# Windowed attention, 5x5 depthwise convolution and quantised 3x3 convolutions, with normalisations

A Trainium2 kernel in Tile, and a series of changes to it. Each change is traced through the code, then its result is given.

For each image the kernel walks nine overlapping bands of 16 rows. `attention(t)` runs on nine windows of a band, while `beside(t)` interleaves the first normalisation of the next band, the projection and `p0` work of the preceding band, and depthwise-convolution steps popped from `todo`. Each entry of `units` names an image and a range of 16-row groups. `conv_steps(n)` loads padded rows of `y2_d`, multiplies on PE into `ps_m`, copies the result to `cv`, writes statistics into column `n` of `st0`, and queues stores to `cv_d` that `run` and `flush` issue on SP one step later. After the bands, `bn_aggr` reduces `st0`, and the remaining loops read `cv_d` block by block for the pointwise convolution and then run the two 3x3 convolutions. PE, Activation, DVE and SP keep the order of the code inside the `tc.manual_schedule` region of the fast pass, and tile dependencies supply the waits between engines.

## The inputs

The reference program's inputs, by name, type and shape:

~~~text
x: float32 [4, 128, 128, 128]
L0_conv_ln1_g: float32 [128]
L0_conv_ln1_b: float32 [128]
L0_conv_w_qkv: float32 [128, 384]
L0_conv_w_out: float32 [128, 128]
L0_conv_b_out: float32 [128]
L0_conv_ln2_g: float32 [128]
L0_conv_ln2_b: float32 [128]
L0_conv_w_p0: float32 [128, 256]
L0_conv_b_p0: float32 [256]
L0_conv_dw_k: float32 [256, 1, 5, 5]
L0_conv_bn_g: float32 [256]
L0_conv_bn_b: float32 [256]
L0_conv_w_p2: float32 [256, 128]
L0_conv_b_p2: float32 [128]
L1_conv_w1: float32 [128, 128, 3, 3]
L1_conv_w2: float32 [128, 128, 3, 3]
L1_conv_gamma1: float32 [128]
L1_conv_beta1: float32 [128]
L1_conv_gamma2: float32 [128]
L1_conv_beta2: float32 [128]
~~~

## The kernel

This version passes the check below. Parts that the changes do not touch are left out, as marked.

~~~python
from contextlib import ExitStack, nullcontext
import concourse.bass as bass
import concourse.tile as tile
from concourse import bass_isa, mybir
from concourse.masks import make_identity
from concourse._compat import with_exitstack
F32 = mybir.dt.float32
F8 = mybir.dt.float8e4
AF = mybir.ActivationFunctionType
ALU = mybir.AluOpType
AX = mybir.AxisListType
P = 128
HEADS = 4
HD = P // HEADS
RS = 16
STEP = RS - 2
NR = (P - RS) // STEP + 1
NT = RS * RS
RB = 4
LB = 8
NBLK = P // RB
QW = P + 2
LN_EPS = 1e-5
BN_EPS = 1e-5
ROUND = 12582912.0
N_TAPS = 25
MAX_SCORE = 64.0
GR = 16
CW = P // 2
KD = 2 * (GR + 4)
NCK = 8
def row_chunks(start, stop, n=RB):
    return [(r, min(n, stop - r)) for r in range(start, stop, n)]
# ... lines 34 to 61 left out
):
    nc = tc.nc
    B = x.shape[0]
    PSUM = bass.MemoryType.PSUM
    tag = "s" if safe else "f"
    const = ctx.enter_context(tc.tile_pool(name=f"const_{tag}", bufs=1))
    dram = ctx.enter_context(
        tc.tile_pool(name=f"dram_{tag}", bufs=1, space=bass.MemoryType.DRAM)
    )
    xf_d = [dram.tile([P, P * P], F32, name=f"xf_d{b}") for b in range(B)]
    y2_d = [dram.tile([P + 4, 2, 2 * P, CW], F32, name=f"y2_d{b}") for b in range(B)]
    cv_d = [dram.tile([P // GR, 2 * P, GR * P], F32, name=f"cv_d{b}") for b in range(B)]
    dw_d = dram.tile([2 * NCK, KD, 3, 16 * 32], F32, name="dw_d")
    pad_d = dram.tile([2 * GR + 3, 7, 2 * P], F32, name="pad_d")
    band_d = dram.tile([32, 3, KD, 2 * P], F32, name="band_d")
    c1_d = [dram.tile([P, P * P], F32, name=f"c1_d{b}") for b in range(B - 1)]
    id_d = [dram.tile([P, P * P], F32, name=f"id_d{b}") for b in range(B)]
    def vector(v, name):
        n = v.shape[0] // P
        t = const.tile([P, n], F32, name=name)
        nc.sync.dma_start(out=t, in_=v.rearrange("(h p) -> p h", p=P))
        return t
    nc.scalar.preload_act_table_set("natural_log_exp_and_others")
    ident = const.tile([P, P], F32, name="ident")
    make_identity(nc, ident)
    ones = const.tile([P, HD], F32, name="ones")
    nc.vector.memset(ones, 1.0)
    eps_t = const.tile([P, 1], F32, name="eps_t")
    nc.vector.memset(eps_t, LN_EPS)
    mhalf = const.tile([P, 2], F32, name="mhalf")
    nc.vector.memset(mhalf, -0.5)
    wqkv = const.tile([P, 3 * P], F32, name="wqkv")
    nc.sync.dma_start(out=wqkv, in_=w_qkv)
    g1, b1 = vector(ln1_g, "g1"), vector(ln1_b, "b1")
    wo = const.tile([P, P], F32, name="wo")
    nc.sync.dma_start(out=wo, in_=w_out)
    bo = vector(b_out, "bo")
    g2, b2 = vector(ln2_g, "g2"), vector(ln2_b, "b2")
    wp0 = const.tile([P, 2, P], F32, name="wp0")
    nc.sync.dma_start(out=wp0, in_=w_p0.rearrange("p (h m) -> p h m", h=2))
    bp0 = vector(b_p0, "bp0")
    with (
        tc.tile_pool(name=f"prep_{tag}", bufs=1) as prep,
        tc.tile_pool(name=f"ps_p_{tag}", bufs=1, space=PSUM) as ps_p,
    ):
        center = prep.tile([P, P], F32, name="center")
        nc.vector.tensor_scalar(center, ident, -1.0 / P, None, ALU.add)
        nc.vector.tensor_scalar(wqkv[:, :P], wqkv[:, :P], float(HD) ** -0.5, None, ALU.mult)
        pb = ps_p.tile([P, 8], F32, name="pb")
        qb = const.tile([P, 1], F32, name="qb")
        nc.tensor.matmul(pb[:, 0:1], wqkv[:, :P], b1, start=True, stop=True)
        nc.vector.tensor_copy(qb, pb[:, 0:1])
        bv = prep.tile([P, 1], F32, name="bv")
        nc.tensor.matmul(pb[:, 1:2], wqkv[:, 2 * P :], b1, start=True, stop=True)
        nc.vector.tensor_copy(bv, pb[:, 1:2])
        nc.tensor.matmul(pb[:, 2:3], wo, bv, start=True, stop=True)
        nc.vector.tensor_tensor(bo, pb[:, 2:3], bo, ALU.add)
        for h in range(2):
            nc.tensor.matmul(pb[:, 3 + h : 4 + h], wp0[:, h, :], b2, start=True, stop=True)
        nc.vector.tensor_tensor(bp0, pb[:, 3:5], bp0, ALU.add)
        nc.vector.tensor_scalar(wqkv, wqkv, g1, None, ALU.mult)
        nc.vector.tensor_scalar(wp0, wp0, g2, None, ALU.mult)
        for w in (wqkv, wp0.rearrange("p h m -> p (h m)")):
            n = w.shape[1]
            pw = ps_p.tile([P, 3 * P], F32, name="pw")
            nc.tensor.matmul(pw[:, :n], center, w, start=True, stop=True)
            nc.vector.tensor_copy(w, pw[:, :n])
    quad = const.tile([P, HEADS], F32, name="quad")
    nc.vector.tensor_reduce(quad, ident.rearrange("p (q d) -> p q d", d=32), AX.X, ALU.add)
    bands = [(b, i) for b in range(B) for i in range(NR)]
    units = [(b, 0, P // GR) for b in range(B - 1)] + [(B - 1, g, P // GR // 2) for g in (0, P // GR // 2)]
    st0 = const.tile([P, NCK, 2, 4, len(units), 6], F32, name="st0")
    with ExitStack() as actx:
        pool = lambda name, bufs, **k: actx.enter_context(
            tc.tile_pool(name=f"{name}_{tag}", bufs=bufs, **k)
        )
        xp, rp, yp, op = pool("xp", 3), pool("rp", 2), pool("yp", 2), pool("op", 2)
        y2p, up, cp = pool("y2p", 1), pool("up", 3), pool("cp", 2)
        work, dev, xnp, xfp = pool("work", 1), pool("dev", 2), pool("xnp", 3), pool("xfp", 1)
        att, attn_t = pool("att", 2 if safe else 4), pool("attn_t", 2 if safe else 3)
        rowp = pool("rowp", 4, space=bass.MemoryType.DRAM)
        small, sums = pool("small", 6), pool("sums", 1)
        ps_s, ps_o, ps_m = (pool(n, k, space=PSUM) for n, k in (("ps_s", 1), ("ps_o", 1), ("ps_m", 3)))
        y2t = [[y2p.tile([P, RB, 2, CW], F32, name=f"y2_{h}{n}") for n in range(2)] for h in range(2)]
        stores = []
        xb, xr, yr, qs, kr, ob = {}, {}, {}, {}, {}, {}
        def scratch(n):
            return up.tile([P, 32 * CW], F32, name="u")[:, :n]
        def band_matrices():
            held = {}
            def zeros():
                zero = scratch(2 * 2 * 2 * CW)
                nc.gpsimd.memset(zero, 0.0)
                held["taps"] = taps = scratch(2 * P)[:N_TAPS]
                nc.sync.dma_start(out=taps, in_=dw_k.rearrange("c o i j -> (o i j) c"))
                n = (2 * GR + 3) * 7 * 2 * P // P
                nc.sync.dma_start(
                    out=pad_d.rearrange("y x c -> (y x c)").rearrange("(p n) -> p n", p=P),
                    in_=zero[:, :n],
                )
                held["zero"] = zero
            def edges(b):
                for d in (y2_d[b][0:2], y2_d[b][P + 2 :]):
                    nc.sync.dma_start(
                        out=d.rearrange("r e c x -> (r e c x)").rearrange("(p n) -> p n", p=P),
                        in_=held["zero"],
                    )
            def padded_taps():
                for dy in range(5):
                    nc.sync.dma_start(
                        out=pad_d[GR - 1 + dy, 1:6, :], in_=held["taps"][5 * dy : 5 * dy + 5, :]
                    )
            def by_outputs(ro):
                for eo in range(2):
                    nc.sync.dma_start(
                        out=band_d[2 * ro + eo].rearrange("s (r e) c -> s r (e c)", e=2),
                        in_=bass.AP(
                            pad_d.tensor,
                            pad_d[GR - 1 - ro, 1 - eo, 0:1].offset,
                            [[4 * P, 3], [7 * 2 * P, GR + 4], [1, 4 * P]],
                        ),
                    )
            def load(c, s):
                by_m = scratch(32 * 64)[:KD].rearrange("p (m c) -> p m c", m=32)
                nc.sync.dma_start(
                    out=by_m, in_=band_d[:, s, :, c : c + 64].rearrange("m p c -> p m c")
                )
                held[c, s] = by_m
            def turn(c, s):
                by_c = scratch(32 * 64)[:KD]
                copy = nc.scalar.copy if s % 2 else nc.vector.tensor_copy
                copy(by_c.rearrange("p (c m) -> p m c", m=32), held.pop((c, s)))
                nc.sync.dma_start(
                    out=dw_d[c // 16 : (c + 64) // 16, :, s, :].rearrange("k p n -> p k n"),
                    in_=by_c.rearrange("p (k n) -> p k n", n=16 * 32),
                )
            def several(*steps):
                def run_all():
                    for s in steps:
                        s()
                return run_all
            each = lambda f, args: [lambda a=a: f(*a) for a in args]
            pieces = [(c, s) for c in range(0, 2 * P, 64) for s in range(3)]
            steps = [several(zeros, *each(edges, [(b,) for b in range(B)])), padded_taps]
            for n in range(0, GR, 2):
                steps.append(several(*each(by_outputs, [(ro,) for ro in range(n, n + 2)])))
            steps += [lambda: None]
            for n in range(0, len(pieces) + 2, 2):
                steps.append(
# ... lines 211 to 213 left out
        def quantised(n, w):
            q = const.tile([P, 9, P], F8, name=f"wq{n}")
            ks = const.tile([P, 1], F32, name=f"kscale{n}")
            wq.append(q)
            kscale.append(ks)
            held = {}
            def load():
                held["w"] = scratch(9 * P)
                nc.sync.dma_start(out=held["w"], in_=w)
            def largest():
                am = small.tile([P, 1], F32, name="am")
                nc.vector.tensor_reduce(am, held["w"], AX.X, ALU.max, apply_absolute_value=True)
                held["alpha"] = small.tile([P, 1], F32, name="alpha")
                nc.gpsimd.partition_all_reduce(held["alpha"], am, P, bass_isa.ReduceOp.max)
            def scales():
                alpha = held["alpha"]
                nc.vector.tensor_scalar(alpha, alpha, 1e-12, None, ALU.add)
                nc.vector.tensor_scalar(ks, alpha, 1.0 / 105.0, None, ALU.mult)
                held["ra"] = small.tile([P, 1], F32, name="ra")
                nc.vector.reciprocal(held["ra"], alpha)
            def clip():
                nc.vector.tensor_scalar(held["w"], held["w"], held["ra"], 1.0, ALU.mult, ALU.min)
            def widen():
                nc.vector.tensor_scalar(held["w"], held["w"], -1.0, 7.0, ALU.max, ALU.mult)
            def to_int():
                nc.vector.tensor_scalar(held["w"], held["w"], ROUND, None, ALU.add)
            def to_f8():
                nc.vector.tensor_scalar(
                    q.rearrange("p t o -> p (t o)"), held["w"], ROUND, None, ALU.subtract, saturate=False
                )
            def clip_all():
                scales()
                clip()
            return [load, largest, clip_all, widen, to_int, to_f8]
        def normalise(src, n):
            held = {}
            w = n // 4
            def squares():
                held["sq"] = sq = work.tile([P, LB * P], F32, name="sq")
                nc.scalar.activation(sq[:, :n], src(), AF.Square)
            def variance():
                ps = ps_m.tile([P, 2, 256], F32, name="pm")
# ... lines 256 to 261 left out
                held["rstd"] = rstd = dev.tile([P, 256], F32, name="rstd")
# ... lines 263 to 268 left out
            def deviation():
                rstd = held.pop("rstd")[:, :w]
                nc.scalar.activation(rstd, rstd, AF.Ln, bias=eps_t)
                nc.scalar.activation(rstd, rstd, AF.Exp, scale=-0.5)
                held["row"] = row = rowp.tile([4, 256], F32, name="row")
                nc.scalar.dma_start(out=row[:, :w], in_=rstd[0:P:32, :])
            def spread():
                row = held.pop("row")
                held["xn"] = xn = xnp.tile([P, LB * P], F32, name="xn")
                nc.sync.dma_start(
                    out=xn[:, :n].rearrange("p (q w) -> p q w", q=4),
                    in_=bass.AP(row.tensor, row.offset, [[0, P], [256, 4], [1, w]]),
                )
            def scaled():
                xn = held.pop("xn")
                halves = [xn[:, hh * n // 2 : (hh + 1) * n // 2] for hh in range(2)]
                for hh, t in enumerate(halves):
                    nc.vector.tensor_tensor(t, t, src()[:, hh * n // 2 : (hh + 1) * n // 2], ALU.mult)
                return halves
            return squares, variance, deviation, spread, scaled
        def store(out, in_):
            stores.append((out, in_))
        def flush(n):
            for out, in_ in stores[:n]:
                nc.sync.dma_start(out=out, in_=in_)
            del stores[:n]
        def rows_of(t, r, n):
            return t[:, r : r + n, :].rearrange("p r c -> p (r c)")
        def windows(a, n):
            a = a[:, : n * P]
            return bass.AP(a.tensor, a.offset, [a.ap[0], [STEP, NR], [P, n], [1, RS]])
        def load_rows(pool, name, t, r, n):
            b, i = bands[t]
            xt = pool.tile([P, LB * P], F32, name=name)
            nc.sync.dma_start(
                out=xt[:, : n * P].rearrange("p (r c) -> p r c", c=P),
                in_=x[b, :, i * STEP + r : i * STEP + r + n, :],
            )
            return xt
        def row_blocks(t):
            return row_chunks(0 if bands[t][1] == 0 else 2, RS, LB)
        def load_ahead(t, n):
            if t + 1 < len(bands):
                nxt = row_blocks(t + 1)[n]
                xb[t + 1, nxt[0]] = load_rows(xp, "xt", t + 1, *nxt)
        def ln1_begin(t):
            b, i = bands[t]
            qs[t] = yp.tile([P, RS, P], F32, name="q")
            if i:
                nc.gpsimd.tensor_copy(rows_of(qs[t], 0, 2), rows_of(qs[t - 1], RS - 2, 2))
            for held, name in ((yr, "yr"), (kr, "kr")):
                held[t] = yp.tile([P, NR, RS, RS], F32, name=name)
                if i:
                    nc.gpsimd.tensor_copy(
                        held[t][:, :, 0:2, :], held[t - 1][:, :, RS - 2 :, :]
                    )
        def ln1_chunks(t):
            chunks = []
            for at, (r, n) in enumerate(row_blocks(t)):
                held = {}
                squares, variance, deviation, spread, scaled = normalise(lambda r=r, n=n: xb[t, r][:, : n * P], n * P)
                def second(r=r, n=n, at=at, held=held, scaled=scaled):
                    held["xn"] = scaled()
                    load_ahead(t, at)
                    for hh in range(2):
                        nc.gpsimd.tensor_copy(
                            yr[t][:, :, r + hh * n // 2 : r + (hh + 1) * n // 2, :],
                            windows(held["xn"][hh], n // 2),
                        )
                def project(m, hh, r=r, n=n // 2, held=held):
                    r = r + hh * n
                    pm = ps_m.tile([P, 512], F32, name="pm")
# ... lines 341 to 353 left out
                )
            return chunks
        def post_begin(t):
            b, i = bands[t]
            rows = RS if i == NR - 1 else STEP
            o = ob[t]
            if i:
                nc.gpsimd.tensor_tensor(o[:, 0:2, :], o[:, 0:2, :], ob[t - 1][:, RS - 2 :, :], ALU.add)
                nc.gpsimd.tensor_scalar(o[:, 0:2, :], o[:, 0:2, :], 0.5, 1.0, ALU.mult, ALU.mult)
            seam = o[:, :rows, STEP : STEP * NR].rearrange("p r (j c) -> p r j c", c=STEP)[:, :, :, 0:2]
            nc.gpsimd.tensor_scalar(seam, seam, 0.5, 1.0, ALU.mult, ALU.mult)
        def finished(t):
            return row_chunks(0, RS if bands[t][1] == NR - 1 else STEP, LB)
        def fetch(t, n):
            xr[t, n] = load_rows(rp, "xr", t, *finished(t)[n])
        def post_chunks(t):
            b, i = bands[t]
            chunks = []
            for at, (r, n) in enumerate(finished(t)):
                held = {}
                squares, variance, deviation, spread, scaled = normalise(
                    lambda n=n, held=held: held["xf"][:, : n * P], n * P
                )
                def project(hh, r=r, n=n, at=at, held=held):
                    if hh == 0:
                        held["xf"] = xfp.tile([P, LB * P], F32, name="xf")
                    px = slice(hh * n // 2 * P, (hh + 1) * n // 2 * P)
                    pm = ps_m.tile([P, 512], F32, name="pm")
                    po = pm[:, : n // 2 * P]
                    nc.tensor.matmul(po, wo, rows_of(ob[t], r + hh * n // 2, n // 2), start=True, stop=True)
                    nc.vector.scalar_tensor_tensor(
                        held["xf"][:, px], po, bo, xr[t, at][:, px], ALU.add, ALU.add
                    )
                    if hh:
# ... lines 388 to 391 left out
                def second(held=held, scaled=scaled):
                    held["xn"] = scaled()
                def p0(h, hh, r=r, n=n // 2, held=held):
                    row = i * STEP + r + hh * n
                    pm = ps_m.tile([P, 512], F32, name="pm")
                    nc.tensor.matmul(
                        pm[:, : n * P], wp0[:, h, :], held["xn"][hh], start=True, stop=True
                    )
                    y = y2t[h].pop(0)
                    y2t[h].append(y)
                    nc.scalar.activation(
# ... lines 403 to 408 left out
                            "r e p x -> p (r e) x"
                        ),
                        y[:, :n].rearrange("p r e x -> p (r e) x"),
                    )
                chunks.append(
                    [lambda p=project: p(0), lambda p=project: p(1), squares, variance, deviation, spread, second]
                    + [lambda p=p0, h=h, hh=hh: p(h, hh) for hh in range(2) for h in range(2)]
                )
            return chunks
        def conv_steps(n):
            b, g0, ng = units[n]
            nc_ = 32 // ng
            tiles = [(k, jj, c) for k in range(NCK) for jj in range(2) for c in range(0, 8, nc_)]
            steps, U, W = [], {}, {}
            def load(at):
                k, jj, c = tiles[at]
                if c == 0:
                    W[k, jj] = up.tile([P, 3, 8, 32], F32, name="w")
                ut = up.tile([P, 32 * CW], F32, name="u").rearrange(
                    "p (g c x) -> p g c x", g=ng, c=nc_
                )
                U[at] = ut
                for half in range(2):
                    ch = 32 * k + 16 * half + 8 * jj + c
                    if c == 0:
                        nc.sync.dma_start(
                            out=W[k, jj][64 * half : 64 * half + KD].rearrange("p s c m -> p s (c m)"),
                            in_=dw_d[2 * k + half, :, :, 256 * jj : 256 * jj + 256],
                        )
                    for a, z in ((0, GR), (GR, GR + 4)):
                        nc.sync.dma_start(
                            out=ut[64 * half + 2 * a : 64 * half + 2 * z].rearrange(
                                "p g c x -> p g (c x)"
                            ),
                            in_=bass.AP(
                                y2_d[b].tensor,
                                y2_d[b][GR * g0 + a, 0, ch, 0:1].offset,
                                [[2 * P * CW, 2 * (z - a)], [GR * 2 * 2 * P * CW, ng], [1, nc_ * CW]],
                            ),
                        )
            def products(at):
                k, jj, c0 = tiles[at]
                ut, wt = U.pop(at), W[k, jj]
                nj = nc_ // 4
                pc = [ps_m.tile([P, nj, ng, CW], F32, name="pm") for _ in range(2)]
                for j in range(nj):
                    for s, (a, z) in ((1, (0, CW)), (0, (1, CW)), (2, (0, CW - 1))):
                        for half in range(2):
                            hs = slice(64 * half, 64 * half + KD)
                            for q in range(4):
                                c = 4 * j + q
                                nc.tensor.matmul(
                                    pc[half][32 * q : 32 * q + 32, j, :, a:z],
                                    wt[hs, s, c0 + c, :], ut[hs, :, c, a + s - 1 : z + s - 1],
                                    start=(s == 1), stop=(s == 2),
                                )
                for half in range(2):
                    cv = cp.tile([P, nj, ng, CW], F32, name=f"c{half}")
                    nc.scalar.copy(
                        cv.rearrange("p j g x -> p (j g x)"), pc[half].rearrange("p j g x -> p (j g x)")
                    )
                    for j in range(nj):
                        nc.vector.bn_stats(
                            st0[:, k, half, 2 * jj + c0 // 4 + j, n, :], cv[:, j].rearrange("p g x -> p (g x)")
                        )
                        ch = 32 * k + 16 * half + 8 * jj + c0 + 4 * j
                        store(
                            bass.AP(
                                cv_d[b].tensor,
                                cv_d[b][g0, ch, 0:1].offset,
                                [[CW, P], [2 * P * GR * P, ng], [1, CW]],
                            ),
                            cv[:, j],
                        )
            def begin():
                load(0)
                load(1)
            steps.append(begin)
            for at in range(len(tiles)):
                def one(at=at):
                    if at + 2 < len(tiles):
                        load(at + 2)
                    products(at)
                steps.append(one)
            return steps
        def attention(t):
            b, i = bands[t]
            S = {}
            def begin():
                ob[t] = op.tile([P, RS, P], F32, name="ob")
            def queries(j, hs, r=0, n=RS):
                return qs[t][hs, r : r + n, j * STEP : j * STEP + RS]
            def region(src, j):
                return src[t][:, j].rearrange("p r c -> p (r c)")
            def values_in(j):
                pv = ps_m.tile([P, 2, P], F32, name="pm")
                for c in range(2):
                    nc.tensor.matmul(
                        pv[:, c, :], region(yr, j)[:, c * P : (c + 1) * P], wqkv[:, 2 * P :], start=True, stop=True
                    )
                v = attn_t.tile([P, 2, P], F32, name="v")
                nc.scalar.copy(v, pv)
                S["v", j] = v
            def scores(j):
                sc = [ps_s.tile([P, 2, 2, NT], F32, name=f"sc{p}") for p in range(2)]
# ... lines 514 to 522 left out
                for p in range(2):
                    pt = att.tile([P, 2, 2, NT], F32, name="pt")
                    nc.scalar.activation(pt, sc[p], AF.Exp)
                    S["pt", j].append(pt)
            def halves(j):
                S["sm", j] = []
                for p in range(2):
                    sm = sums.tile([P, 2, NT], F32, name=f"sm{p}")
                    pt = S["pt", j][p]
                    add = nc.vector.tensor_tensor if p else nc.gpsimd.tensor_tensor
                    add(sm, pt[:, :, 0, :], pt[:, :, 1, :], ALU.add)
                    S["sm", j].append(sm)
            def scores_safe(j):
                S["pt", j] = [att.tile([P, 2, 2, NT], F32, name="pt") for p in range(2)]
                qt = attn_t.tile([P, NT], F32, name="rd")
# ... lines 538 to 540 left out
                for h in range(HEADS):
                    hs = slice(h * HD, (h + 1) * HD)
                    sc = ps_s.tile([P, 2, 2, NT], F32, name=f"sc{h % 2}")
# ... lines 544 to 549 left out
                    nmax = small.tile([P, 2], F32, name="nmax")
                    nc.vector.tensor_reduce(nmax, sc[:, 0], AX.X, ALU.max, negate=True)
                    pr = attn_t.tile([P, 2, NT], F32, name="pr")
                    den = small.tile([P, 2], F32, name="den")
# ... lines 554 to 569 left out
            def values(j):
                pt, v = S.pop(("pt", j)), S.pop(("v", j))
                po = ps_o.tile([P, 2, NT], F32, name="po")
                for kc in range(2):
# ... lines 574 to 579 left out
                if not safe:
                    sm = S.pop(("sm", j))
                    for h in range(HEADS):
                        hs = slice(h * HD, (h + 1) * HD)
# ... lines 584 to 586 left out
                o, po_ = ob[t], po[:, 0, :].rearrange("p (r c) -> p r c", c=RS)
                new = o[:, :, j * STEP + 2 if j else 0 : j * STEP + RS]
                part = attn_t.tile([P, RS, 2], F32, name="part")
                if safe:
                    nc.vector.tensor_copy(new, po_[:, :, 2 if j else 0 :])
                    if j:
                        nc.vector.tensor_copy(part, po_[:, :, 0:2])
                else:
                    rd = sums.tile([P, NT], F32, name="rd")
                    nc.vector.reciprocal(rd, po[:, 1, :])
                    rd_ = rd.rearrange("p (r c) -> p r c", c=RS)
                    nc.vector.tensor_tensor(new, po_[:, :, 2 if j else 0 :], rd_[:, :, 2 if j else 0 :], ALU.mult)
                    if j:
                        nc.vector.tensor_tensor(part, po_[:, :, 0:2], rd_[:, :, 0:2], ALU.mult)
# ... lines 601 to 604 left out
            if safe:
                return scores_safe, lambda j: None, values_in, values
            return scores, halves, values_in, values
        def beside(t):
            one = ln1_chunks(t + 1) if t + 1 < T else []
            two = post_chunks(t - 1) if t else []
            if t >= 2:
                b, i = bands[t - 2]
                if i == NR - 1 and b < B - 1:
                    todo.extend(conv_steps(b))
                    share[0] = -(-len(todo) // (NR if b < B - 2 else 5))
                elif b == B - 1 and i == 4:
                    todo.extend(conv_steps(B - 1))
                    share[0] = -(-len(todo) // 3)
            conv = [todo.pop(0) for _ in range(min(share[0], len(todo)))]
            a1, a2 = one if one else ([None] * 9,) * 2
            b1, b2 = two if two else ([None] * 11,) * 2
            if t == T:
                return [lambda: fetch(t - 1, 1), *b1, *b2, *conv]
            c = [[] for _ in range(NR)]
            for j in sorted((0, 3, 5, 7, 1, 2, 8, 4, 6)[: len(conv)]):
                c[j] = [conv.pop(0)]
            x1 = lambda: fetch(t, 0)
            x2 = (lambda: fetch(t - 1, 1)) if t else None
            return [
                ([], [x2, a1[0], *c[0]], []),
                ([a1[1]], [b1[0], b1[1], *c[1]], [a1[2], b1[2]]),
                ([b1[3]], [a1[3], *c[2]], [b1[4], a2[0]]),
                ([a2[1]], [b1[5], *c[3]], [a1[4], a2[2]]),
                ([], [b1[6], a2[3], a1[5], a1[6], *c[4]], [b2[0], b2[1], b2[2]]),
                ([b2[3]], [a1[7], a1[8], *c[5]], [b2[4], a2[4], b1[7], b1[8]]),
                ([], [b2[5], b1[9], b1[10], *c[6]], [a2[5], a2[6]]),
                ([], [b2[6], x1, a2[7], a2[8]], c[7]),
                ([], [b2[7], b2[8], *c[8]], [b2[9], b2[10]]),
            ]
        def run(steps):
            for s in steps:
                if s:
                    n = len(stores)
                    s()
                    flush(n)
        T = len(bands)
        todo, share = [], [3]
        wq, kscale = [], []
        for pair in zip(quantised(0, w1), quantised(1, w2)):
            todo.append(lambda pair=pair: [s() for s in pair])
        todo += band_matrices()
        for blk in row_blocks(0):
            xb[0, blk[0]] = load_rows(xp, "xt", 0, *blk)
        bng, bnb = vector(bn_g, "bng"), vector(bn_b, "bnb")
        wp2 = const.tile([P, 2, P], F32, name="wp2")
        nc.sync.dma_start(out=wp2, in_=w_p2.rearrange("(h p) m -> p h m", p=P))
        bp2 = vector(b_p2, "bp2")
        ga1, be1 = vector(gamma1, "ga1"), vector(beta1, "be1")
        ga2, be2 = vector(gamma2, "ga2"), vector(beta2, "be2")
        MANUAL = {
            mybir.EngineType.PE, mybir.EngineType.Activation, mybir.EngineType.DVE, mybir.EngineType.SP
        }
        with nullcontext() if safe else tc.manual_schedule(engines=MANUAL):
            ln1_begin(0)
            for steps in zip(*ln1_chunks(0)):
                run(steps)
            last = None
            for t in range(T):
                flush(len(stores))
                scores, halves, values_in, values = attention(t)
                if t + 1 < T:
                    ln1_begin(t + 1)
                for j, side in enumerate(beside(t)):
                    scores(j)
                    if last:
                        last()
                    run(side[0])
                    halves(j)
                    if j == 0 and t:
                        post_begin(t - 1)
                    run(side[1])
                    values_in(j)
                    run(side[2])
                    last = lambda j=j, values=values: values(j)
            last()
            post_begin(T - 1)
            flush(len(stores))
            run(beside(T))
            flush(len(stores))
            run(todo + conv_steps(len(units) - 1))
            flush(len(stores))
    def batchnorm(stats, n, gamma, beta, ks, name):
        mv = const.tile([P, n, 2], F32, name=f"mv{name}")
        for h in range(n):
            nc.vector.bn_aggr(mv[:, h, :], stats[h].rearrange("p c s -> p (c s)"))
        return affine(mv[:, :, 0], mv[:, :, 1], n, gamma, beta, ks, name)
    def affine(mean, var, n, gamma, beta, ks, name):
        rs = const.tile([P, n], F32, name=f"rs{name}")
        if ks is None:
            nc.vector.tensor_scalar(rs, var, BN_EPS, None, ALU.add)
        else:
            nc.vector.tensor_scalar(rs, var, ks, None, ALU.mult)
            nc.vector.tensor_scalar(rs, rs, ks, BN_EPS, ALU.mult, ALU.add)
        nc.gpsimd.tensor_tensor(rs, rs, mhalf[:, :n], ALU.pow)
        scale = const.tile([P, n], F32, name=f"scale{name}")
        nc.vector.tensor_tensor(scale, rs, gamma, ALU.mult)
        if ks is not None:
            nc.vector.tensor_scalar(scale, scale, ks, None, ALU.mult)
        shift = const.tile([P, n], F32, name=f"shift{name}")
        nc.vector.tensor_tensor(shift, mean, scale, ALU.mult)
        nc.vector.tensor_tensor(shift, beta, shift, ALU.subtract)
        return scale, shift
    mv0 = const.tile([P, 2, 2], F32, name="mv0")
    with (
        tc.tile_pool(name=f"bn0_{tag}", bufs=1) as bn0,
        tc.tile_pool(name=f"ps_q_{tag}", bufs=1, space=PSUM) as ps_q,
    ):
        nk = NCK * 2 * 4
        mv = bn0.tile([P, 2, nk], F32, name="mvp")
        flat = st0.rearrange("p k a j n s -> p (k a j) (n s)")
        for k in range(nk):
            nc.vector.bn_aggr(mv[:, :, k], flat[:, k, :])
        sq = bn0.tile([P, nk], F32, name="sqp")
        nc.vector.tensor_tensor(sq, mv[:, 0, :], mv[:, 0, :], ALU.mult)
        nc.vector.tensor_tensor(mv[:, 1, :], mv[:, 1, :], sq, ALU.add)
        all1 = bn0.tile([P, 1], F32, name="all1")
        nc.vector.memset(all1, 1.0 / 32)
        pq = ps_q.tile([P, 2, 2], F32, name="pq")
        for m in range(2):
            ex = bn0.tile([P, nk, 4], F32, name=f"ex{m}")
            for q in range(4):
                nc.vector.tensor_scalar(ex[:, :, q], mv[:, m, :], quad[:, q : q + 1], None, ALU.mult)
            for h in range(2):
                nc.tensor.matmul(
# ... lines 735 to 739 left out
        sq0 = bn0.tile([P, 2], F32, name="sq0")
        nc.vector.tensor_tensor(sq0, mv0[:, 0, :], mv0[:, 0, :], ALU.mult)
        nc.vector.tensor_tensor(mv0[:, 1, :], mv0[:, 1, :], sq0, ALU.subtract)
    sc0, sh0 = affine(mv0[:, 0, :], mv0[:, 1, :], 2, bng, bnb, None, "0")
    if not safe:
        with (
            tc.tile_pool(name="prep2", bufs=1) as prep,
            tc.tile_pool(name="ps_p2", bufs=1, space=PSUM) as ps_p,
        ):
            sq = prep.tile([P, 2 * P], F32, name="sq")
            nc.vector.tensor_tensor(sq, wqkv[:, : 2 * P], wqkv[:, : 2 * P], ALU.mult)
            all1 = prep.tile([P, P], F32, name="all1")
            nc.vector.memset(all1, 1.0)
            pn = ps_p.tile([P, 2 * P], F32, name="pn")
            nc.tensor.matmul(pn, all1, sq, start=True, stop=True)
            norm = prep.tile([P, 2 * HEADS], F32, name="norm")
# ... lines 756 to 758 left out
            mask = prep.tile([P, HEADS], F32, name="mask")
# ... lines 760 to 762 left out
            qb2 = prep.tile([P, 1], F32, name="qb2")
            nc.vector.tensor_tensor(qb2, qb, qb, ALU.mult)
            nc.vector.tensor_scalar(mask, mask, qb2, None, ALU.mult)
            pq = ps_p.tile([P, HEADS], F32, name="pq")
            nc.tensor.matmul(pq, all1, mask, start=True, stop=True)
            bound = prep.tile([P, HEADS], F32, name="bound")
# ... lines 769 to 771 left out
            top = prep.tile([P, 1], F32, name="top")
# ... lines 773 to 776 left out
    st1 = const.tile([P, B * NBLK, 6], F32, name="st1")
    st2 = const.tile([P, B * NBLK, 6], F32, name="st2")
    q1p = ctx.enter_context(tc.tile_pool(name="q1p", bufs=1))
    ps_c = ctx.enter_context(tc.tile_pool(name="ps_c", bufs=4, space=PSUM))
    def padded(pool, name):
        q = pool.tile([P, QW, QW], F8, name=name)
        nc.gpsimd.memset(q[:, 0, :], 0.0)
        nc.gpsimd.memset(q[:, QW - 1, :], 0.0)
        nc.gpsimd.memset(q[:, 1 : QW - 1, 0:1], 0.0)
        nc.gpsimd.memset(q[:, 1 : QW - 1, QW - 1 :], 0.0)
        return q
    def conv3x3(q, w, k):
        pc = ps_c.tile([P, RB, P], F32, name="pc")
        for t in range(9):
            dy, dx = divmod(t, 3)
            nc.tensor.matmul(
                pc, w[:, t, :], q[:, k * RB + dy : k * RB + dy + RB, dx : dx + P],
                start=(t == 0), stop=(t == 8),
            )
        return pc
    def stats_of(st, n, pc):
        nc.vector.bn_stats(st[:, n, :], pc.rearrange("p r c -> p (r c)"))
    blocks = [(b, k) for b in range(B) for k in range(NBLK)]
    c1_s = q1p.tile([P, P * P], F32, name="c1_s")
    q1 = [padded(q1p, f"q1_{b}") for b in range(B)]
    with (
        tc.tile_pool(name="ld", bufs=3) as ld,
        tc.tile_pool(name="bw", bufs=2) as bw,
        tc.tile_pool(name="ps_b", bufs=2, space=PSUM) as ps_b,
    ):
        loaded = {}
        def load(n):
            b, k = blocks[n]
            px = slice(k * RB * P, (k + 1) * RB * P)
            cv = ld.tile([P, 2, RB * P], F32, name="cv")
            nc.sync.dma_start(
                out=cv,
                in_=cv_d[b][k // 4].rearrange("(h p) n -> p h n", p=P)[
                    :, :, k % 4 * RB * P : (k % 4 + 1) * RB * P
                ],
            )
            xf = ld.tile([P, RB * P], F32, name="xfl")
            nc.sync.dma_start(out=xf, in_=xf_d[b][:, px])
            loaded[n] = cv, xf
        def first_conv(n):
            b, k = blocks[n]
            px = slice(k * RB * P, (k + 1) * RB * P)
            pc = conv3x3(q1[b], wq[0], k)
            stats_of(st1, n, pc)
            o = bw.tile([P, RB * P], F32, name="c1") if b < B - 1 else c1_s[:, px]
            nc.scalar.copy(o, pc.rearrange("p r c -> p (r c)"))
            if b < B - 1:
                nc.sync.dma_start(out=c1_d[b][:, px], in_=o)
        load(0)
        load(1)
        for n, (b, k) in enumerate(blocks):
# ... lines 833 to 835 left out
            ge = bw.tile([P, 2, RB * P], F32, name="ge")
# ... lines 837 to 843 left out
            pb = ps_b.tile([P, RB * P], F32, name="pb")
            for h in range(2):
                nc.tensor.matmul(pb, wp2[:, h, :], ge[:, h, :], start=(h == 0), stop=(h == 1))
            y = ld.tile([P, RB * P], F32, name="y")
            nc.vector.scalar_tensor_tensor(y, pb, bp2, xf, ALU.add, ALU.add)
            nc.sync.dma_start(out=id_d[b][:, k * RB * P : (k + 1) * RB * P], in_=y)
            a = bw.tile([P, RB * P], F32, name="a")
# ... lines 851 to 864 left out
    ew = ctx.enter_context(tc.tile_pool(name="ew", bufs=3))
    firsts = {}
    def second_conv(n):
        b, k = blocks[n]
        pc = conv3x3(q2[b], wq[1], k)
        stats_of(st2, n, pc)
        if b == B - 1:
            nc.scalar.copy(
                c1_s[:, k * RB * P : (k + 1) * RB * P], pc.rearrange("p r c -> p (r c)")
            )
    def load_first(n):
        b, k = blocks[n]
        px = slice(k * RB * P, (k + 1) * RB * P)
        if b == B - 1:
            firsts[n] = c1_s[:, px]
            return
        firsts[n] = ew.tile([P, RB * P], F32, name="c1l")
        nc.sync.dma_start(out=firsts[n], in_=c1_d[b][:, px])
    load_first(0)
    load_first(1)
    for n, (b, k) in enumerate(blocks):
        if n + 2 < len(blocks):
            load_first(n + 2)
        a = ew.tile([P, RB * P], F32, name="a")
# ... lines 889 to 900 left out
    def load_id(n):
        b, k = blocks[n]
        t = ew.tile([P, RB * P], F32, name="idt")
        nc.sync.dma_start(out=t, in_=id_d[b][:, k * RB * P : (k + 1) * RB * P])
        idt[n] = t
# ... lines 906 to 908 left out
    for at, n in enumerate(order):
# ... lines 910 to 916 left out
        z = ew.tile([P, RB * P], F32, name="z")
# ... lines 918 to 922 left out
def conv_seq_kernel(tc: tile.TileContext, *args: bass.AP):
    nc = tc.nc
    with tc.tile_pool(name="flag", bufs=1) as fp:
        flag = fp.tile([1, 1], mybir.dt.int32, name="flag")
        layers(tc, False, flag, *args)
        large = nc.values_load(flag[0:1, 0:1])
        with tc.If(large > 0):
            layers(tc, True, flag, *args)
_INS = [
# ... lines 932 to 936 left out
def kernel(**inputs):
# ... lines 938 to 944 left out
    for name in _INS:
# ... lines 946 to 951 left out
        args.append(nc.dram_tensor(f"in_{name}_dram", a.shape, _mybir.dt.from_np(a.dtype), kind="ExternalInput").ap())
    args.append(nc.dram_tensor("out_0_dram", tuple(inputs["x"].shape), _mybir.dt.float32, kind="ExternalOutput").ap())
# ... lines 954 to 958 left out
~~~

## The check

Each version is built for the chip and then run in the instruction-level simulator with its race detector on. The run must end, and the outputs must be finite and agree with the reference within bounds. A version can fail by a data race (a PSUM bank conflict among them), a semaphore race, a deadlock, NaN or inf, wrong values, a read of memory that it has not written, or a refusal by the build. The simulator fills memory that was never written with NaN and refuses most reads of bytes that still belong to an earlier tile. Tile gives a tile its slot at its first write; tiles of one tag take their slots in the order in which the code first writes them, while other ready work may be reordered; a deadlock over slots is found when the kernel is built.

## Change 1, to the kernel above

This one passes the check and is taken as given; a later change starts from it.

~~~diff
--- before.py
+++ after.py
@@ -415,9 +415,15 @@
                     + [lambda p=p0, h=h, hh=hh: p(h, hh) for hh in range(2) for h in range(2)]
                 )
             return chunks
-        def conv_steps(n):
+        def weights(wt, k, jj):
+            for half in range(2):
+                nc.sync.dma_start(
+                    out=wt[64 * half : 64 * half + KD].rearrange("p s c m -> p s (c m)"),
+                    in_=dw_d[2 * k + half, :, :, 256 * jj : 256 * jj + 256],
+                )
+        def conv_steps(n, up=up, cp=cp, ahead=2, all_w=None):
             b, g0, ng = units[n]
-            nc_ = 32 // ng
+            nc_ = min(8, 32 // ng)
             tiles = [(k, jj, c) for k in range(NCK) for jj in range(2) for c in range(0, 8, nc_)]
             steps, U, W = [], {}, {}
             def load(at):
~~~

## Change 2, on top of change 1

~~~diff
--- before.py
+++ after.py
@@ -129,19 +129,22 @@
     quad = const.tile([P, HEADS], F32, name="quad")
     nc.vector.tensor_reduce(quad, ident.rearrange("p (q d) -> p q d", d=32), AX.X, ALU.add)
     bands = [(b, i) for b in range(B) for i in range(NR)]
-    units = [(b, 0, P // GR) for b in range(B - 1)] + [(B - 1, g, P // GR // 2) for g in (0, P // GR // 2)]
+    units = [(b, 0, P // GR) for b in range(B - 1)] + [(B - 1, g, n) for g, n in ((0, 4), (4, 2), (6, 2))]
     st0 = const.tile([P, NCK, 2, 4, len(units), 6], F32, name="st0")
     with ExitStack() as actx:
         pool = lambda name, bufs, **k: actx.enter_context(
             tc.tile_pool(name=f"{name}_{tag}", bufs=bufs, **k)
         )
-        xp, rp, yp, op = pool("xp", 3), pool("rp", 2), pool("yp", 2), pool("op", 2)
+        rp, op = pool("rp", 2), pool("op", 2)
         y2p, up, cp = pool("y2p", 1), pool("up", 3), pool("cp", 2)
         work, dev, xnp, xfp = pool("work", 1), pool("dev", 2), pool("xnp", 3), pool("xfp", 1)
+        rowp = pool("rowp", 4, space=bass.MemoryType.DRAM)
+        small = pool("small", 6)
+        ps_s, ps_o, ps_m = (pool(n, k, space=PSUM) for n, k in (("ps_s", 1), ("ps_o", 1), ("ps_m", 3)))
+        bctx = actx.enter_context(ExitStack())
+        pool = lambda name, bufs: bctx.enter_context(tc.tile_pool(name=f"{name}_{tag}", bufs=bufs))
+        xp, yp, sums = pool("xp", 3), pool("yp", 2), pool("sums", 1)
         att, attn_t = pool("att", 2 if safe else 4), pool("attn_t", 2 if safe else 3)
-        rowp = pool("rowp", 4, space=bass.MemoryType.DRAM)
-        small, sums = pool("small", 6), pool("sums", 1)
-        ps_s, ps_o, ps_m = (pool(n, k, space=PSUM) for n, k in (("ps_s", 1), ("ps_o", 1), ("ps_m", 3)))
         y2t = [[y2p.tile([P, RB, 2, CW], F32, name=f"y2_{h}{n}") for n in range(2)] for h in range(2)]
         stores = []
         xb, xr, yr, qs, kr, ob = {}, {}, {}, {}, {}, {}
@@ -428,19 +431,17 @@
             steps, U, W = [], {}, {}
             def load(at):
                 k, jj, c = tiles[at]
-                if c == 0:
+                if all_w:
+                    W[k, jj] = all_w[k, jj]
+                elif c == 0:
                     W[k, jj] = up.tile([P, 3, 8, 32], F32, name="w")
-                ut = up.tile([P, 32 * CW], F32, name="u").rearrange(
+                    weights(W[k, jj], k, jj)
+                ut = up.tile([P, 32 * CW], F32, name="u")[:, : ng * nc_ * CW].rearrange(
                     "p (g c x) -> p g c x", g=ng, c=nc_
                 )
                 U[at] = ut
                 for half in range(2):
                     ch = 32 * k + 16 * half + 8 * jj + c
-                    if c == 0:
-                        nc.sync.dma_start(
-                            out=W[k, jj][64 * half : 64 * half + KD].rearrange("p s c m -> p s (c m)"),
-                            in_=dw_d[2 * k + half, :, :, 256 * jj : 256 * jj + 256],
-                        )
                     for a, z in ((0, GR), (GR, GR + 4)):
                         nc.sync.dma_start(
                             out=ut[64 * half + 2 * a : 64 * half + 2 * z].rearrange(
@@ -487,13 +488,13 @@
                             cv[:, j],
                         )
             def begin():
-                load(0)
-                load(1)
+                for at in range(ahead):
+                    load(at)
             steps.append(begin)
             for at in range(len(tiles)):
                 def one(at=at):
-                    if at + 2 < len(tiles):
-                        load(at + 2)
+                    if at + ahead < len(tiles):
+                        load(at + ahead)
                     products(at)
                 steps.append(one)
             return steps
@@ -621,12 +622,19 @@
                     share[0] = -(-len(todo) // (NR if b < B - 2 else 5))
                 elif b == B - 1 and i == 4:
                     todo.extend(conv_steps(B - 1))
-                    share[0] = -(-len(todo) // 3)
+                    share[0] = NR
+                elif b == B - 1 and i == 6:
+                    todo.extend(conv_steps(B))
             conv = [todo.pop(0) for _ in range(min(share[0], len(todo)))]
             a1, a2 = one if one else ([None] * 9,) * 2
             b1, b2 = two if two else ([None] * 11,) * 2
             if t == T:
-                return [lambda: fetch(t - 1, 1), *b1, *b2, *conv]
+                c = conv[:8] + [None] * (8 - len(conv[:8]))
+                todo[:0] = conv[8:]
+                return [
+                    *b1[:4], c[0], b1[4], c[1], c[2], b1[5], c[3], b1[6], *b2[:4], b1[7], b1[8], b2[4],
+                    b1[9], b1[10], c[4], b2[5], c[5], c[6], b2[6], c[7], *b2[7:],
+                ]
             c = [[] for _ in range(NR)]
             for j in sorted((0, 3, 5, 7, 1, 2, 8, 4, 6)[: len(conv)]):
                 c[j] = [conv.pop(0)]
@@ -691,9 +699,19 @@
             last()
             post_begin(T - 1)
             flush(len(stores))
-            run(beside(T))
+            fetch(T - 1, 1)
+            bctx.close()
+            wall = actx.enter_context(tc.tile_pool(name=f"wall_{tag}", bufs=1))
+            tail = actx.enter_context(tc.tile_pool(name=f"tail_{tag}", bufs=4))
+            all_w = {}
+            for n, s in enumerate(beside(T)):
+                if n < 2 * NCK:
+                    k = divmod(n, 2)
+                    all_w[k] = wall.tile([P, 3, 8, 32], F32, name=f"w{n}")
+                    weights(all_w[k], *k)
+                run([s])
             flush(len(stores))
-            run(todo + conv_steps(len(units) - 1))
+            run(todo + conv_steps(len(units) - 1, tail, tail, 4, all_w))
             flush(len(stores))
     def batchnorm(stats, n, gamma, beta, ks, name):
         mv = const.tile([P, n, 2], F32, name=f"mv{name}")
~~~

The change splits the last image's second unit in two, closes the attention pools before the tail, and runs the final unit from `tail` with weights held in `all_w`. Two things are to be checked: whether `load(at + ahead)` can get its `u` slot in the four-buffer `tail` without a circular wait, and whether the `y2_d` rows read by `conv_steps(B)` are written when it is queued.

`begin` fills the four `u` slots of `tail` with `load(0)` to `load(3)`. Step `at` issues `load(at + ahead)` before `products(at)`, so tile `at + 4` waits on SP for the matmuls that read tile `at`. Those matmuls stand on PE, and the Trainium skill ("Trainium Architecture — The Big Picture") gives every engine its own instruction stream. They need `u` tile `at` and `all_w`, which SP issued earlier, and `pm` slots, which earlier copies to `cv` free; the 30 entries of `beside(T)` cover all 16 weight tiles. `cv` of `products(at)` reuses the slot of `products(at - 4)`, whose stores are flushed after step `at - 3`, ahead of `load(at + 2)`. No wait closes a circle.

`units[B]` is `(B - 1, 4, 2)`. Its loads touch `y2_d` rows 64 to 99, which are image rows 62 to 97. The branch `i == 6` is taken at `t = T - 1`; `post_chunks` of band 6 ran one trip earlier and ends at row 6·14 + 13 = 97. `flush(len(stores))` opens the trip, ahead of every load. Of the 17 queued steps, nine run there and eight through `c`.

Verdict: it passes the check.

Result: the version passed the check.

## Change 3, on top of change 2

~~~diff
--- before.py
+++ after.py
@@ -622,9 +622,7 @@
                     share[0] = -(-len(todo) // (NR if b < B - 2 else 5))
                 elif b == B - 1 and i == 4:
                     todo.extend(conv_steps(B - 1))
-                    share[0] = NR
-                elif b == B - 1 and i == 6:
-                    todo.extend(conv_steps(B))
+                    share[0] = -(-len(todo) // 3)
             conv = [todo.pop(0) for _ in range(min(share[0], len(todo)))]
             a1, a2 = one if one else ([None] * 9,) * 2
             b1, b2 = two if two else ([None] * 11,) * 2
~~~

The change removes the branch that queues `conv_steps(B)` at band 6 and sets `share[0]` to a third of `todo` at band 4. Two things are to be checked: whether the list built from `c` in `beside(T)` is well formed for the number of steps left in `conv`, and whether every entry of `units` has its `st0` column and `cv_d` groups written before they are read.

`conv_steps(B - 1)` has 17 steps: `begin` and 16 tiles. `share[0]` becomes 6, so trips T - 3, T - 2 and T - 1 take 6, 6 and 5. At `t == T` `conv` is empty, `c` is eight times `None`, and the list still has 11 + 11 + 8 = 30 entries. `run` skips `None`, and the loop over them loads all 16 weight tiles. This place holds.

`units` has B + 2 entries. `beside` queues `conv_steps(b)` for `b < B - 1` and `conv_steps(B - 1)`; the closing call is `conv_steps(len(units) - 1)`, which is B + 1. No call has `n` equal to B, the entry `(B - 1, 4, 2)`. `products` writes `st0` only at its own `n`, so column B is never written. `flat` joins `n` and `s`, and `nc.vector.bn_aggr(mv[:, :, k], flat[:, k, :])` reads every column, column B included, from `k` = 0 on.

Groups 4 and 5 of `cv_d[B - 1]` are unwritten too, but `load` reads them only from block 16 of the last image, far later in the code.

Verdict: it reads memory that it has not written, or goes out of bounds.

Result: the version read memory that it had not written, or went out of bounds.

~~~text
RuntimeError: Attempt to read data for sbuf tensor st0_149 (id: 24) accessed memory that's partially uninitialized
~~~

## Change 4, on top of change 2

~~~diff
--- before.py
+++ after.py
@@ -629,12 +629,7 @@
             a1, a2 = one if one else ([None] * 9,) * 2
             b1, b2 = two if two else ([None] * 11,) * 2
             if t == T:
-                c = conv[:8] + [None] * (8 - len(conv[:8]))
-                todo[:0] = conv[8:]
-                return [
-                    *b1[:4], c[0], b1[4], c[1], c[2], b1[5], c[3], b1[6], *b2[:4], b1[7], b1[8], b2[4],
-                    b1[9], b1[10], c[4], b2[5], c[5], c[6], b2[6], c[7], *b2[7:],
-                ]
+                return [lambda: fetch(t - 1, 1), *b1, *b2, *conv]
             c = [[] for _ in range(NR)]
             for j in sorted((0, 3, 5, 7, 1, 2, 8, 4, 6)[: len(conv)]):
                 c[j] = [conv.pop(0)]
@@ -699,19 +694,9 @@
             last()
             post_begin(T - 1)
             flush(len(stores))
-            fetch(T - 1, 1)
-            bctx.close()
-            wall = actx.enter_context(tc.tile_pool(name=f"wall_{tag}", bufs=1))
-            tail = actx.enter_context(tc.tile_pool(name=f"tail_{tag}", bufs=4))
-            all_w = {}
-            for n, s in enumerate(beside(T)):
-                if n < 2 * NCK:
-                    k = divmod(n, 2)
-                    all_w[k] = wall.tile([P, 3, 8, 32], F32, name=f"w{n}")
-                    weights(all_w[k], *k)
-                run([s])
+            run(beside(T))
             flush(len(stores))
-            run(todo + conv_steps(len(units) - 1, tail, tail, 4, all_w))
+            run(todo + conv_steps(len(units) - 1))
             flush(len(stores))
     def batchnorm(stats, n, gamma, beta, ks, name):
         mv = const.tile([P, n, 2], F32, name=f"mv{name}")
~~~

The change restores the plain step list in `beside(T)` and runs the final unit from `up` and `cp` with default arguments, without `wall`, `tail` or the early `bctx.close()`. Two things are to be checked: whether `up` and `cp` have enough slots for the final unit's `u`, `w` and `cv` tiles, and whether `xr[T - 1, 1]` is fetched before `project` reads it.

The final unit is `(B - 1, 6, 2)`, so `nc_` is 8 and each of its 16 tiles has `c == 0` and takes one `u` and one `w`. `up` has three buffers per name. With `ahead` at 2, `load(at + 2)` reuses the slots of tile `at - 1`, whose last readers are the matmuls of `products(at - 1)`, one step earlier in the code. `cp` has two buffers for each of `c0` and `c1`; `products(at)` reuses those of `products(at - 2)`, whose stores `run` flushes at the end of step `at - 1`. Every wait points backwards. At `t == T` `conv` holds the last eight steps of `conv_steps(B)`, and `*conv` runs them, so no `st0` column is missed.

`lambda: fetch(t - 1, 1)` stands first in the list, and `project` of the second chunk is `b2[0]`, after eleven `b1` steps. `rp` has two buffers. The new `xr` reuses the slot of `xr[T - 2, 1]`, whose last reader `b2[1]` ran in trip T - 1; `xr[T - 1, 0]` holds the other. No pool is opened beyond those the bands already used.

Verdict: it passes the check.

Result: the version passed the check.

## Change 5, on top of change 2

~~~diff
--- before.py
+++ after.py
@@ -629,8 +629,7 @@
             a1, a2 = one if one else ([None] * 9,) * 2
             b1, b2 = two if two else ([None] * 11,) * 2
             if t == T:
-                c = conv[:8] + [None] * (8 - len(conv[:8]))
-                todo[:0] = conv[8:]
+                c = [todo.pop(0) if todo else None for _ in range(8)]
                 return [
                     *b1[:4], c[0], b1[4], c[1], c[2], b1[5], c[3], b1[6], *b2[:4], b1[7], b1[8], b2[4],
                     b1[9], b1[10], c[4], b2[5], c[5], c[6], b2[6], c[7], *b2[7:],
~~~

The change fills the eight slots of `c` in `beside(T)` by popping from `todo`, instead of taking them from `conv` and returning the excess to `todo`. Two things are to be checked: whether every step already popped into `conv` when `t == T` is still executed by `run`, and whether the returned list has at least `2 * NCK` entries so that `all_w` is complete.

At `t = T - 1` `conv_steps(B)` puts 17 steps in `todo`, and nine are popped: `begin` and tiles 0 to 7. At `t == T` the line `conv = [todo.pop(0) for _ in range(min(share[0], len(todo)))]` comes first and takes the other eight, which empties `todo`. The new comprehension then finds `todo` empty eight times, so `c` is all `None`. The returned list names `b1`, `b2` and `c` but not `conv`, so tiles 8 to 15 never reach `run`.

The list has 11 + 11 + 8 = 30 entries, above `2 * NCK` = 16, so `all_w` is complete and the closing unit runs.

Tile `at` is `2 * k + jj`, so the lost tiles are `k` = 4 to 7, and `st0[:, 4:8, :, :, B, :]` is never written. The closing call writes only column B + 1. In `flat` the row index is 8·k + 4·a + j: rows 0 to 31 are complete, and `bn_aggr` on row 32 reads the unwritten column B of `st0`. The same channels of groups 4 and 5 in `cv_d[B - 1]` are missing, but `load` reads those later in the code.

Verdict: it reads memory that it has not written, or goes out of bounds.

Result: the version read memory that it had not written, or went out of bounds.

~~~text
RuntimeError: Attempt to read data for sbuf tensor st0_149 (id: 24) accessed memory that's partially uninitialized
~~~
